# A change to a kernel

A Trainium2 kernel in raw Bass for eight cores. Each change is traced through the code before it is run; then its result is given, and at the end why.

## The inputs

From the reference program:

~~~python
kernel_name = 'mk_adaln_ffn_d2_seqx_r4_e9cbd0'
~~~

The reference program's inputs, by name, type and shape, before any split over the cores:

~~~text
x: float32 [64, 64, 1024]
cond_128: float32 [64, 128]
fside_S_0: float32 [64]
L0_cond_W0: float32 [128, 128]
L0_cond_b0: float32 [128]
L0_cond_W1: float32 [128, 128]
L0_cond_b1: float32 [128]
L0_cond_W2: float32 [128, 8]
L0_cond_b2: float32 [8]
L0_cond_weight: float32 [8, 64, 64, 1]
L0_cond_bias_k: float32 [8, 64]
L0_ffn_A: float32 [64, 16, 1024]
L0_ffn_B: float32 [64, 1024, 16]
L0_ffn_Wr: float32 [64, 1024]
L1_cond_weight: float32 [64, 16, 9]
L1_cond_c_weight: float32 [64, 128]
L1_ffn_qw: int32 [1024, 1024]
L1_ffn_sw: float32 []
L1_ffn_bias: float32 [1024]
~~~

## The kernel

This version passes the check below. Parts that the changes do not touch are left out, as marked.

~~~python
import numpy as np
import concourse.bass as bass
from concourse import mybir
from contextlib import ExitStack
NCORES = 8
def adaln_ffn_core(nc, x, xa, mlp, rowvec, mixk, wr, a1, an, b, q, conv_taps, sw, bias, out):
    f32, f32r, bf16, i32 = mybir.dt.float32, mybir.dt.float32r, mybir.dt.bfloat16, mybir.dt.int32
    ALU, ACT, AX = mybir.AluOpType, mybir.ActivationFunctionType, mybir.AxisListType
    P = 128
    T, _, L = x.shape
    NG, CG = 4, 16
    C = NG * CG
    BT = P // C
    NB = BT * T
    NK = rowvec.shape[1] - C - P - T
    ROWS = T * P
    E = HID = P
    LC = L // P
    KX = wr.shape[1] // LC
    JC = an.shape[0]
    R = JC * P // KX
    D = NO = L
    HALF = 512
    KH = JC // 2
    SCALING = 32.0 / R
    LOWEST = -3.4028234663852886e38
    PH = P // CG
    M = L // PH
    PAD = 4
    NQ = 2
    OG = C // NG
# ... lines 32 to 34 left out
    WK = 0
    CW = WK + C * NK
    OWN = CW + C
    DIAG = OWN + BT
    BIAS_K = DIAG + NK
    BIAS_OWN = BIAS_K + P
    MIXK = BIAS_OWN + NK
    with ExitStack() as ctx:
        base = -(-nc.sbuf_base // 64) * 64
        SIZE = {f32: 4, f32r: 4, i32: 4, bf16: 2}
        free = [base]
        def sb(name, shape, dt=f32, at=free):
            size = SIZE[dt]
            for n in shape[1:]:
                size *= n
            here = at[0]
            at[0] += -(-size // 32) * 32
            return nc.alloc_sbuf_tensor_at(name, shape, dt, offset=here)
        xb_at = [free[0]]
        xb = sb("xb", [P, T, L])
        xb_end = free[0]
        NRAW = 4
        raw_at = [free[0]]
        raw = [sb(f"raw{i}", [P, L]) for i in range(NRAW)]
        xt_at = [free[0]]
        hg_hi = sb("hg_hi", [P, JC, ROWS], f32r)
        hg_lo = sb("hg_lo", [P, JC, ROWS], f32r)
        xt_end = free[0]
        late_at = [free[0]]
# ... lines 64 to 72 left out
        slots4_at = [free[0]]
        x1_ph = sb("x1_ph", [P, PH, M])
        x1_ph_end = free[0]
        b_hi = sb("b_hi", [P, JC, D], f32r)
        b_hi_end = free[0]
        b_lo = sb("b_lo", [P, JC, D], bf16)
        b_lo_end = free[0]
        NLATE = 3
# ... lines 81 to 85 left out
        runs_at = [free[0]]
        runs = sb("runs", [P, BT * NG, M + 1])
        bias_bc = sb("bias_bc", [P, NO])
        g_t = sb("g_t", [P, ROWS])
        ctx_bc = sb("ctx_bc", [P, ROWS])
        agg_b = sb("agg_b", [P, T, P])
        rs_t = sb("rs_t", [P, JC])
        sw_bc = sb("sw_bc", [P, 1])
        ident = sb("ident", [P, P])
        assert free[0] <= nc.sbuf_usable_end
        x_hi = sb("x_hi", [P, LC, ROWS], f32r, xt_at)
        x_lo = sb("x_lo", [P, LC, ROWS], f32r, xt_at)
        assert xt_at[0] <= xt_end
        slots_at, slots2_at = [b_hi_end - JC * D * 4], [b_lo_end - JC * D * 2]
        slots = (raw + [sb(f"slot{i}", [P, L], f32, slots_at) for i in range(JC - NLATE)]
                 + [sb(f"slot{i}", [P, L], f32, slots2_at) for i in range(JC - NLATE, JC - NLATE + 2)]
                 + [sb(f"slot{i}", [P, L], f32, slots3_at) for i in range(JC - NLATE + 2, JC - NLATE + 4)]
                 + [sb(f"slot{JC - NLATE + 4}", [P, L], f32, slots4_at)])
        assert slots3_at[0] <= taps_end and slots4_at[0] <= x1_ph_end
# ... lines 105 to 107 left out
        runs_lo = sb("runs_lo", [P, BT * NG, M + 1], bf16, late_at)
        z = sb("z", [P, PH, P], f32, late_at)
        z_hi = [sb("z_hi0", [P, PH, P], f32r, late_at), sb("z_hi1", [P, PH, P], f32r, raw_at)]
        z_lo = [sb("z_lo0", [P, PH, P], f32r, late_at), sb("z_lo1", [P, PH, P], f32r, raw_at)]
        taps_raw = sb("taps_raw", [P, NQ, NG, P], f32, runs_at)
        assert late_at[0] <= late_end
        wr_parts = sb("wr_parts", [P, LC, 2 * KX], f32r, xb_at)
        wr_raw = sb("wr_raw", [P, LC, KX], f32, xb_at)
        bias_terms = sb("bias_terms", [P, T, P], f32, xb_at)
        bias_lo_at = [xb_at[0]]
        bias_lo = sb("bias_lo", [P, T, P], f32r, bias_lo_at)
        sc_t = sb("sc_t", [P, ROWS], f32, xb_at)
        agg_w = sb("agg_w", [P, T, P], f32, xb_at)
        prod = sb("prod", [P, 2, C, NK], f32, xb_at)
        assert xb_at[0] <= xb_end
        bias_hi = sb("bias_hi", [P, T, P], f32r, stage_at)
        ones_r = sb("ones_r", [P, P], f32r, stage_at)
        assert stage_at[0] <= stage_end
        mlp_sb = sb("mlp_sb", [P, NB + 2 * HID + 2 + NK], f32, early_at)
        mixk_sb = sb("mixk_sb", [P, MIXK], f32, early_at)
        rowvec_sb = sb("rowvec_sb", [NB, NK + C + P + T], f32, early_at)
        h_mlp = sb("h_mlp", [HID, 2, NB], f32, early_at)
        ones = sb("ones", [P, P], f32, early_at)
# ... lines 131 to 157 left out
        ctx_rows = nc.dram_tensor("ctx_rows", [NB, C], f32, kind="Internal").ap()
        x1_phases = nc.dram_tensor("x1_phases", [T, PH, P, M], f32, kind="Internal").ap()
        ps = ctx.enter_context(nc.psum_tensor("ps", [P, 8, HALF], f32))
        P0 = (0, 1, 2, 3)
        SC_T, SMALL, AGG_B = 4, 5, 7
        MLP, LOGITS, ATT, CTX = 0, 2 * NB, 2 * NB + NK, 2 * NB + (1 + T) * NK
        P1 = (6, 7, 0, 4)
        SC, RSW, G_T = 0, T * KX, 1
        MIX = ((2, 3, 4, 5), (6, 7, 0, 1), (6, 7, 0, 1), (6, 7, 0, 1))
        X1 = (2, 3)
        Z = (4, 6)
        Y = (0, 1)
        def sem(name):
            return ctx.enter_context(nc.semaphore(name))
        mlp_in, rowvec_in, mixk_in = sem("mlp_in"), sem("rowvec_in"), sem("mixk_in")
        x_in = [sem(f"x_in{t}") for t in range(T)]
        wr_in, taps_in, bias_in = sem("wr_in"), sem("taps_in"), sem("bias_in")
        raw_in = [sem(f"raw_in{i}") for i in range(len(slots))]
        zeroed, consts, filler_sb = sem("zeroed"), sem("consts"), sem("filler_sb")
# ... lines 177 to 182 left out
        mix_step, agg_w_sb, agg_hi_sb, agg_lo_sb = sem("mix_step"), sem("agg_w_sb"), sem("agg_hi_sb"), sem("agg_lo_sb")
        ones_r_sb, bias_hi_sb, bias_lo_sb = sem("ones_r_sb"), sem("bias_hi_sb"), sem("bias_lo_sb")
        bias_terms_sb, agg_b_ps, agg_b_sb = sem("bias_terms_sb"), sem("agg_b_ps"), sem("agg_b_sb")
        ctx_ps, ctx_sb, ctx_out, ctx_in = sem("ctx_ps"), sem("ctx_sb"), sem("ctx_out"), sem("ctx_in")
        b_own_step = sem("b_own_step")
        wr_hi_sb, wr_lo_sb, rsw_sb, rs_sb = sem("wr_hi_sb"), sem("wr_lo_sb"), sem("rsw_sb"), sem("rs_sb")
# ... lines 189 to 195 left out
        hg_hi_sb, hg_lo_sb = sem("hg_hi_sb"), sem("hg_lo_sb")
        x1_ps, x1_ph_sb, x1_sb, x1_bias = sem("x1_ps"), sem("x1_ph_sb"), sem("x1_sb"), sem("x1_bias")
        x1_phases_in = [sem(f"x1_phases_in{t}") for t in range(T)]
        runs_in = [sem(f"runs_in{t}") for t in range(T)]
# ... lines 200 to 203 left out
        LOADS = [(("xa", 0), 4), (("xa", 1), 5), (("xa", 2), 6), (("xa", 3), 7), (("xa", 4), 8), (("xa", 5), 9),
# ... lines 205 to 210 left out
        ORDER = [load for load, _ in LOADS]
        SLOT = dict(LOADS)
        SOURCE = {"xa": xa, "a1": a1, "an": an, "b": b, "q": q}
        def users(which, n):
            place = ORDER.index((which, n))
            return [load for load in ORDER[:place] if SLOT[load] == SLOT[which, n]]
        def raw_of(which, n):
            return slots[SLOT[which, n]]
        def raw_arrived(which, n):
            return raw_in[SLOT[which, n]], 16 * (len(users(which, n)) + 1)
        def upper(plane):
            return plane.bitcast(bf16).rearrange("p (n two) -> p n two", two=2)[:, :, 1]
        def a_lo_of(c):
            return a_lo[:, c, :]
        def a1_raw(c):
            return raw_of("a1", c // 2)[:, c % 2 * HALF:(c % 2 + 1) * HALF]
        def pair(t, half):
            at = MIX[t][2 * half]
            return ps[:, at:at + 2, :].rearrange("p k n -> p (k n)").rearrange("p (c u n) -> p c u n", u=2, n=P)
        block = ctx.enter_context(nc.Block())
        @block.sync
        def _(sp):
            def raw_free(which, n):
                if which == "xa":
                    sp.wait_ge(x_lo_sb, n + 1)
                    sp.wait_ge(a0_lo_sb, n + 1)
                elif which == "a1":
                    sp.wait_ge(a1_lo_sb, 2 * n + 2)
                elif which == "an":
                    sp.wait_ge(rs_sb, n + 1)
                elif which == "b":
                    sp.wait_ge(b_lo_sb, n + 1)
                else:
                    sp.wait_ge(q_sb, n + 1)
            def load(which, n):
                if users(which, n):
                    raw_free(*users(which, n)[-1])
                slot = SLOT[which, n]
                dst = slots[slot][:, :]
                sp.dma_start(dst.bitcast(i32) if which == "q" else dst, SOURCE[which][n, :, :]).then_inc(raw_in[slot], 16)
            load("xa", 0)
            load("xa", 1)
            load("xa", 2)
            sp.dma_start(mixk_sb[:, :], mixk).then_inc(mixk_in, 16)
            load("xa", 3)
            load("xa", 4)
            sp.dma_start(wr_raw[:, :, :].rearrange("p c k -> p (c k)"), wr).then_inc(wr_in, 16)
            for c in range(5, LC):
                load("xa", c)
            for n in range(LC // 2):
                load("a1", n)
# ... lines 262 to 274 left out
            sp.wait_ge(rsw_sb, 1)
            sp.wait_ge(agg_b_ps, 1)
            sp.dma_start(xb[:, 1, :], x[1, :, :]).then_inc(x_in[1], 16)
            sp.wait_ge(sc_ps, 1)
# ... lines 279 to 283 left out
            sp.dma_start(taps_raw[:, :, :, :].rearrange("p q g n -> p (q g n)"), conv_taps).then_inc(taps_in, 16)
            sp.dma_start(sw_bc[:, :], sw.broadcast_to([P, 1])).then_inc(bias_in, 16)
            sp.dma_start(bias_bc[:, :], bias.broadcast_to([P, NO])).then_inc(bias_in, 16)
            sp.dma_start(ctx_bc[:, :], ctx_rows.rearrange("(one b) o -> one (b o)", one=1)
                         .broadcast_to([P, NB * C])).then_inc(ctx_in, 16)
            for n in range(LC):
                load("q", n)
            def to_runs(t):
                sp.wait_ge(x1_ph_sb, 2 * (t + 1))
                sp.dma_start(x1_phases[t].rearrange("h r m -> r h m"), x1_ph[:, :, :]).then_inc(x1_phases_in[t], 16)
                if t == 0:
                    sp.wait_ge(runs_zeroed, 2)
                else:
                    sp.wait_ge(runs_lo_sb, BT * t)
                sp.wait_ge(x1_phases_in[t], 16)
                for lo, m0 in ((0, 1), (PAD, 0)):
                    sp.dma_start(runs[lo * CG:(lo + PAD) * CG, :, m0:m0 + M],
                                 x1_phases[t, PAD - lo:2 * PAD - lo, :, :].rearrange("h (c a) m -> (h c) a m", c=CG)).then_inc(runs_in[t], 16)
            def store(t):
                for h in range(2):
                    sp.wait_ge(y_sb, 2 * t + h + 1)
                    hs = slice(h * HALF, (h + 1) * HALF)
                    sp.dma_start(out[t, :, hs], xb[:, t, hs]).then_inc(y_out, 16)
            for t in range(T):
                to_runs(t)
# ... lines 309 to 312 left out
        def _(pool):
            pool.memset(ident[:, :], 0.0).then_inc(zeroed, 1)
            pool.wait_ge(zeroed, 1)
            pool.affine_select(out=ident[:, :], in_=ident[:, :], compare_op=ALU.not_equal, fill=1.0,
                               base=0, pattern=[[-1, P]], channel_multiplier=1).then_inc(consts, 1)
            pool.memset(ones[:, :], 1.0).then_inc(consts, 1)
            def add_bias(t):
                pool.wait_ge(x1_sb, 2 * (t + 1))
                pool.tensor_tensor(xb[:, t, :], xb[:, t, :], bias_bc[:, :], ALU.add).then_inc(x1_bias, 1)
            pool.wait_ge(mixk_in, 16)
            pool.wait_ge(att_own_sb, 2)
            pool.tensor_tensor(bias_terms[:, :, :], mixk_sb[:, BIAS_K:BIAS_K + P].unsqueeze(1).broadcast_to([P, T, P]),
                               att_own[:, :].unsqueeze(2).broadcast_to([P, T, P]), ALU.mult).then_inc(bias_terms_sb, 1)
            pool.wait_ge(bias_in, 32)
            for t in range(T):
                add_bias(t)
        @block.scalar
        def _(act):
            act.dma_start(mlp_sb[:, :], mlp).then_inc(mlp_in, 16)
            act.dma_start(rowvec_sb[:, :], rowvec).then_inc(rowvec_in, 16)
            act.wait_ge(consts, 1)
            act.activation(warm[:, :], ident[:, 0:1], ACT.Gelu)
            act.wait_ge(mlp_in, 16)
            for n, at in enumerate((B0, B1)):
                act.wait_ge(hid_ps, n + 1)
                act.activation(h_mlp[:, n, :], ps[:, SMALL, MLP + n * NB:MLP + (n + 1) * NB], ACT.Gelu,
                               bias=mlp_sb[:, at:at + 1]).then_inc(hid_sb, 1)
            def xa_lead(c):
                act.wait_ge(*raw_arrived("xa", c))
                act.activation(x_hi[:, c, :], raw_of("xa", c)[:, 0:ROWS], ACT.Copy).then_inc(x_hi_sb, 1)
                if c >= 1:
                    act.activation(a_hi[:, c, :], raw_of("xa", c)[:, ROWS:ROWS + HALF], ACT.Copy).then_inc(a0_hi_sb, 1)
            def a_lead(c):
                if c < LC - 1:
                    act.wait_ge(step_ps, c + 1)
                else:
                    act.wait_ge(p_ps, T)
                act.wait_ge(*raw_arrived("a1", c // 2))
                act.activation(a_hi[:, c, :], a1_raw(c), ACT.Copy).then_inc(a1_hi_sb, 1)
            def row_sum(n):
                act.wait_ge(*raw_arrived("an", n))
                act.activation(raw_of("an", n)[:, :], raw_of("an", n)[:, :], ACT.Copy,
                               accum_out=rs_t[:, n:n + 1]).then_inc(rs_sb, 1)
            def p_lead(half, t):
                act.wait_ge(p_ps, T * half + t + 1)
                act.activation(p_hi[:, t, half * HALF:(half + 1) * HALF], ps[:, (P0, P1)[half][t], :],
                               ACT.Copy).then_inc(p_hi_sb, 1)
            def agg_lead(t):
                act.wait_ge(agg_w_sb, t + 1)
                act.activation(agg_hl[:, t, 0, :], agg_w[:, t, :], ACT.Copy).then_inc(agg_hi_sb, 1)
            def b_lead(n):
                act.wait_ge(*raw_arrived("b", n))
                if n == 0:
                    act.wait_ge(a1_lo_sb, LC)
                elif n <= 4:
                    act.wait_ge(rs_sb, n)
                if n >= JC - NLATE:
                    act.wait_ge(sc_ps, 1)
                act.activation(b_hi[:, n, :], raw_of("b", n)[:, :], ACT.Copy).then_inc(b_hi_sb, 1)
            def q_float(n):
                act.wait_ge(*raw_arrived("q", n))
                act.activation(q_hi[:, n, :], raw_of("q", n)[:, :].bitcast(i32), ACT.Copy).then_inc(q_sb, 1)
            def hg_lead(t, half):
                act.wait_ge(hg_sb, 2 * t + half + 1)
                act.activation(hg_hi[:, half * KH:(half + 1) * KH, t * P:(t + 1) * P], stage[:, half, :, :],
                               ACT.Copy).then_inc(hg_hi_sb, 1)
            def runs_lead(t):
                act.wait_ge(runs_in[t], 32)
                if t >= 1:
                    act.wait_ge(conv_ps, BT * t)
                for bt in range(BT):
                    gs = slice(bt * NG, (bt + 1) * NG)
                    act.activation(runs_hi[:, gs, :], runs[:, gs, :], ACT.Copy).then_inc(runs_hi_sb, 1)
            def z_lead(t):
                act.wait_ge(z_sb, BT * (t + 1))
                if t >= 2:
                    act.wait_ge(y_ps, 2 * (t - 1))
                for h in range(2):
                    hs = slice(h * PH // 2, (h + 1) * PH // 2)
                    act.activation(z_hi[t % 2][:, hs, :], z[:, hs, :], ACT.Copy).then_inc(z_hi_sb, 1)
            xa_lead(0)
            xa_lead(1)
# ... lines 395 to 400 left out
            act.wait_ge(wr_in, 16)
            act.activation(wr_parts[:, :, 0:KX], wr_raw[:, :, :], ACT.Copy).then_inc(wr_hi_sb, 1)
            xa_lead(5)
            xa_lead(6)
            xa_lead(7)
            act.wait_ge(consts, 2)
            act.activation(ones_r[:, :], ones[:, :], ACT.Copy).then_inc(ones_r_sb, 1)
            act.wait_ge(bias_terms_sb, 1)
            act.activation(bias_hi[:, :, :], bias_terms[:, :, :], ACT.Copy).then_inc(bias_hi_sb, 1)
            a_lead(0)
            a_lead(1)
            a_lead(2)
            agg_lead(0)
            a_lead(3)
            a_lead(4)
            agg_lead(1)
            act.wait_ge(agg_b_ps, 1)
            act.activation(agg_b[:, :, :].rearrange("p t n -> p (t n)"), ps[:, AGG_B, :], ACT.Copy).then_inc(agg_b_sb, 1)
            a_lead(5)
            row_sum(0)
            agg_lead(2)
            row_sum(1)
            a_lead(6)
            row_sum(2)
            agg_lead(3)
            act.wait_ge(sc_t_ps, 1)
            act.activation(sc_t[:, :], ps[:, SC_T, :], ACT.Copy).then_inc(sc_t_sb, 1)
            row_sum(3)
            a_lead(7)
            for t in range(T):
                p_lead(0, t)
            b_lead(0)
            row_sum(4)
            row_sum(5)
            p_lead(1, 0)
            row_sum(6)
            act.wait_ge(gate_step, 2)
            act.activation(s_exp, s_exp, ACT.Exp).then_inc(gate_exp, 1)
            row_sum(7)
            b_lead(1)
            b_lead(2)
# ... lines 442 to 446 left out
            act.wait_ge(g_t_ps, 1)
            act.activation(g_t[:, :], ps[:, G_T, :], ACT.Copy).then_inc(g_t_sb, 1)
            b_lead(6)
            hg_lead(0, 0)
            hg_lead(0, 1)
            b_lead(7)
            p_lead(1, 3)
            hg_lead(1, 0)
            hg_lead(1, 1)
            act.wait_ge(b_lo_sb, JC)
            act.wait_ge(taps_in, 16)
            act.activation(taps[:, :, :, 0, :], taps_raw[:, :, :, :], ACT.Copy).then_inc(taps_hi_sb, 1)
            act.wait_ge(p_ps, 2 * T)
            act.wait_ge(h_ps, 8)
            for n in range(LC):
                q_float(n)
            hg_lead(2, 0)
            hg_lead(2, 1)
            hg_lead(3, 0)
            hg_lead(3, 1)
            act.wait_ge(h_ps, 4 * T)
            for t in range(T):
                runs_lead(t)
                z_lead(t)
        @block.vector
        def _(dve):
            dve.memset(filler[:, :], 1.0).then_inc(filler_sb, 1)
            def xa_rest(c):
                dve.wait_ge(x_hi_sb, c + 1)
                dve.tensor_tensor(x_lo[:, c, :], raw_of("xa", c)[:, 0:ROWS], x_hi[:, c, :].bitcast(f32),
                                  ALU.subtract).then_inc(x_lo_sb, 1)
                if c == 0:
                    dve.wait_ge(a0_first_sb, 1)
                else:
                    dve.wait_ge(a0_hi_sb, c)
                dve.tensor_tensor(a_lo_of(c), raw_of("xa", c)[:, ROWS:ROWS + HALF], a_hi[:, c, :].bitcast(f32),
                                  ALU.subtract).then_inc(a0_lo_sb, 1)
            def a_rest(c):
                dve.wait_ge(a1_hi_sb, c + 1)
                dve.tensor_tensor(a_lo_of(c), a1_raw(c), a_hi[:, c, :].bitcast(f32), ALU.subtract).then_inc(a1_lo_sb, 1)
            def mix_terms(t):
                kernels = mixk_sb[:, WK:WK + C * NK].rearrange("p (o k) -> p o k", k=NK)
                dve.tensor_tensor(prod[:, t % 2, :, :], kernels, att[:, t, :].unsqueeze(1).broadcast_to([P, C, NK]),
                                  ALU.mult).then_inc(mix_step, 1)
            def mix_sum(t):
                dve.wait_ge(mix_step, 2 * t + 1)
                dve.tensor_reduce(agg_sum[:, t % 2, :], prod[:, t % 2, :, :], AX.X, ALU.add).then_inc(mix_step, 1)
                dve.wait_ge(mix_step, 2 * t + 2)
                dve.tensor_tensor(agg_w[:, t, :].rearrange("p (c b g) -> p c b g", b=BT, g=NG),
                                  agg_sum[:, t % 2, :].rearrange("p (c g) -> p c g", g=NG).unsqueeze(2).broadcast_to([P, CG, BT, NG]),
                                  mixk_sb[:, OWN:OWN + BT].unsqueeze(1).unsqueeze(3).broadcast_to([P, CG, BT, NG]),
                                  ALU.mult).then_inc(agg_w_sb, 1)
            def agg_rest(t):
                dve.wait_ge(agg_hi_sb, t + 1)
                dve.tensor_tensor(agg_hl[:, t, 1, :], agg_w[:, t, :], agg_hl[:, t, 0, :].bitcast(f32),
                                  ALU.subtract).then_inc(agg_lo_sb, 1)
            def p_rest(half, t):
                ks = slice(half * HALF, (half + 1) * HALF)
                dve.wait_ge(p_hi_sb, T * half + t + 1)
                dve.tensor_tensor(p_lo[:, t, ks], ps[:, (P0, P1)[half][t], :], p_hi[:, t, ks].bitcast(f32),
                                  ALU.subtract).then_inc(p_lo_sb, 1)
            def gated_sum(t):
                for half in range(2):
                    if t >= 1:
                        dve.wait_ge(hg_lo_sb, 2 * (t - 1) + half + 1)
                    dve.wait_ge(h_ps, 4 * t + 2 * half + 2)
                    for c in range(KH):
                        n = half * KH + c
                        last = dve.scalar_tensor_tensor(out=stage[:, half, c, :], in0=agg_b[:, t, :], scalar=rs_t[:, n:n + 1],
                                                        in1=pair(t, half)[:, c, 0, :], op0=ALU.mult, op1=ALU.add)
                    last.then_inc(h_lead, 1)
                for half in range(2):
                    dve.wait_ge(h_lead, 2 * t + half + 1)
                    dve.tensor_tensor(stage[:, half, :, :], pair(t, half)[:, :, 1, :], stage[:, half, :, :],
                                      ALU.add).then_inc(h_sum, 1)
            def gated(t):
                ts = slice(t * P, (t + 1) * P)
                for half in range(2):
                    dve.wait_ge(h_sum, 2 * t + half + 1)
                    dve.tensor_tensor(stage[:, half, :, :], stage[:, half, :, :],
                                      g_t[:, ts].unsqueeze(1).broadcast_to([P, KH, P]), ALU.mult).then_inc(hg_sb, 1)
            def hg_rest(t):
                for half in range(2):
                    cs, ts = slice(half * KH, (half + 1) * KH), slice(t * P, (t + 1) * P)
                    dve.wait_ge(hg_hi_sb, 2 * t + half + 1)
                    dve.tensor_tensor(hg_lo[:, cs, ts], stage[:, half, :, :], hg_hi[:, cs, ts].bitcast(f32),
                                      ALU.subtract).then_inc(hg_lo_sb, 1)
            def b_rest(n):
                dve.wait_ge(b_hi_sb, n + 1)
                if n == JC - NLATE:
                    dve.wait_ge(g_t_ps, 1)
                dve.tensor_tensor(b_lo[:, n, :], raw_of("b", n)[:, :], b_hi[:, n, :].bitcast(f32),
                                  ALU.subtract).then_inc(b_lo_sb, 1)
            def x1_half(t, h):
                xs = xb[:, t, h * HALF:(h + 1) * HALF]
                dve.wait_ge(x1_ps, 2 * t + h + 1)
                dve.wait_ge(x_in[t], 16)
                if t >= 1 and h == 0:
                    dve.wait_ge(x1_phases_in[t - 1], 16)
                dve.scalar_tensor_tensor(out=x1_ph[:, :, h * HALF // PH:(h + 1) * HALF // PH].rearrange("p h m -> p m h"),
                                         in0=ps[:, X1[h], :].rearrange("p (m h) -> p m h", h=PH), scalar=SCALING,
                                         in1=xs.rearrange("p (m h) -> p m h", h=PH),
                                         op0=ALU.mult, op1=ALU.add).then_inc(x1_ph_sb, 1)
                dve.scalar_tensor_tensor(out=xs, in0=ps[:, X1[h], :], scalar=SCALING, in1=xs,
                                         op0=ALU.mult, op1=ALU.add).then_inc(x1_sb, 1)
            def runs_rest(t):
                for bt in range(BT):
                    gs = slice(bt * NG, (bt + 1) * NG)
                    dve.wait_ge(runs_hi_sb, BT * t + bt + 1)
                    dve.tensor_tensor(runs_lo[:, gs, :], runs[:, gs, :], runs_hi[:, gs, :].bitcast(f32),
                                      ALU.subtract).then_inc(runs_lo_sb, 1)
            def z_sum(t):
                for bt in range(BT):
                    n = BT * t + bt
                    parts = ps[:, Z[bt]:Z[bt] + 2, :].rearrange("p k n -> p (k n)").rearrange(
                        "p (g q h o) -> p q g h o", g=NG, q=2, h=PH)
                    zs = z[:, :, :].rearrange("p h (o b g) -> p b g h o", b=BT, g=NG)[:, bt, :, :, :]
                    add = ctx_bc[:, n * C:(n + 1) * C].rearrange("p (g o) -> p g o", g=NG).unsqueeze(2).broadcast_to(
                        [P, NG, PH, OG])
                    dve.wait_ge(conv_ps, n + 1)
                    if t >= 1 and bt == 0:
# ... lines 568 to 571 left out
            def z_rest(t):
                for h in range(2):
                    hs = slice(h * PH // 2, (h + 1) * PH // 2)
                    dve.wait_ge(z_hi_sb, 2 * t + h + 1)
                    dve.tensor_tensor(z_lo[t % 2][:, hs, :], z[:, hs, :], z_hi[t % 2][:, hs, :].bitcast(f32),
                                      ALU.subtract).then_inc(z_lo_sb, 1)
            def result(t):
                dve.wait_ge(x1_bias, t + 1)
                for h in range(2):
                    xs = xb[:, t, h * HALF:(h + 1) * HALF]
                    dve.wait_ge(y_ps, 2 * t + h + 1)
                    dve.scalar_tensor_tensor(out=xs, in0=ps[:, Y[h], :], scalar=sw_bc[:, 0:1], in1=xs,
                                             op0=ALU.mult, op1=ALU.add).then_inc(y_sb, 1)
            dve.wait_ge(*raw_arrived("xa", 0))
            dve.tensor_copy(a_hi[:, 0, :], raw_of("xa", 0)[:, ROWS:ROWS + HALF]).then_inc(a0_first_sb, 1)
            xa_rest(0)
            dve.wait_ge(rowvec_in, 16)
            dve.wait_ge(logits_ps, 1)
            dve.tensor_tensor(l_exp[:, :], ps[0:NB, SMALL, LOGITS:LOGITS + NK], rowvec_sb[:, B2:B2 + NK], ALU.add).then_inc(soft, 1)
            dve.wait_ge(soft, 1)
            dve.tensor_reduce(l_max[:, :], l_exp[:, :], AX.X, ALU.max).then_inc(soft, 1)
# ... lines 593 to 621 left out
            dve.wait_ge(ctx_ps, 1)
            dve.tensor_tensor(ctx_own[:, :], ps[0:NB, SMALL, CTX:CTX + C], rowvec_sb[:, FSIDE:FSIDE + C], ALU.add).then_inc(ctx_sb, 1)
            xa_rest(6)
            mix_terms(0)
            xa_rest(7)
            mix_sum(0)
            mix_terms(1)
            dve.wait_ge(bias_hi_sb, 1)
            dve.tensor_tensor(bias_lo[:, :, :], bias_terms[:, :, :], bias_hi[:, :, :].bitcast(f32), ALU.subtract).then_inc(bias_lo_sb, 1)
            a_rest(0)
            a_rest(1)
# ... lines 633 to 693 left out
            p_rest(1, 1)
            dve.wait_ge(agg_b_sb, 1)
            dve.wait_ge(rs_sb, JC)
            gated_sum(0)
            b_rest(2)
            b_rest(3)
            p_rest(1, 2)
            dve.wait_ge(g_t_sb, 1)
            gated(0)
            hg_rest(0)
            b_rest(4)
            b_rest(5)
            p_rest(1, 3)
            b_rest(6)
            b_rest(7)
            gated_sum(1)
            gated(1)
            hg_rest(1)
            dve.wait_ge(taps_hi_sb, 1)
            dve.tensor_tensor(taps[:, :, :, 1, :], taps_raw[:, :, :, :], taps[:, :, :, 0, :].bitcast(f32),
                              ALU.subtract).then_inc(taps_lo_sb, 1)
            dve.wait_ge(taps_lo_sb, 1)
            dve.memset(runs[0:PAD * CG, :, 0:1], 0.0).then_inc(runs_zeroed, 1)
            dve.memset(runs[PAD * CG:P, :, M:M + 1], 0.0).then_inc(runs_zeroed, 1)
            dve.wait_ge(bias_in, 32)
            dve.wait_ge(ctx_in, 16)
            x1_half(0, 0)
            x1_half(0, 1)
            gated_sum(2)
            gated(2)
            hg_rest(2)
            x1_half(1, 0)
            x1_half(1, 1)
            gated_sum(3)
            gated(3)
            hg_rest(3)
            runs_rest(0)
            x1_half(2, 0)
            x1_half(2, 1)
            z_sum(0)
            z_rest(0)
            runs_rest(1)
            x1_half(3, 0)
            x1_half(3, 1)
            z_sum(1)
            z_rest(1)
# ... lines 740 to 750 left out
        def _(pe):
            def keep_clock(n):
                for _ in range(n):
                    pe.matmul(ps[:, P1[0], :], filler[:, 0:P], filler[:, :], start=True, stop=True)
            def hidden_part(bank, c, t, part, first, final):
                w, v = (x_hi, x_lo, x_hi)[part], (a_hi[:, c, :], upper(a_hi[:, c, :]), a_lo_of(c))[part]
                w = w[:, c, t * P:(t + 1) * P]
                if part >= 1:
                    w = upper(w)
                return pe.matmul(ps[:, bank, :], w, v,
                                 start=(first and part == 0), stop=(final and part == 2))
            def step(c):
                for part in range(3):
                    if part == 0:
                        pe.wait_ge(x_hi_sb, c + 1)
                        if c == 0:
                            pe.wait_ge(a0_first_sb, 1)
                        else:
                            pe.wait_ge(a0_hi_sb, c)
                    elif part == 1:
                        pe.wait_ge(x_lo_sb, c + 1)
                    else:
                        pe.wait_ge(a0_lo_sb, c + 1)
                    for t in range(T):
                        last = hidden_part(P0[t], c, t, part, c == 0, c == LC - 1)
                        if c == LC - 1 and part == 2:
                            last.then_inc(p_ps, 1)
                if c < LC - 1:
                    last.then_inc(step_ps, 1)
            def rest_of(t, chunks):
                for c in chunks:
                    if t == 0:
                        pe.wait_ge(a1_lo_sb, c + 1)
                    hidden_part(P1[t], c, t, 0, c == 0, False)
                for c in chunks:
                    hidden_part(P1[t], c, t, 1, False, False)
                    last = hidden_part(P1[t], c, t, 2, False, c == LC - 1)
                if chunks[-1] == LC - 1:
                    last.then_inc(p_ps, 1)
            def scores_t(c):
                for part, v in enumerate((x_hi, x_lo)):
                    last = pe.matmul(ps[:, SC_T, :], wr_parts[:, c, :], v[:, c, :],
                                     start=(c == 0 and part == 0), stop=(c == LC - 1 and part == 1))
                if c == LC - 1:
                    last.then_inc(sc_t_ps, 1)
            def mixed(t):
                for odd in range(2):
                    at = odd * 2 * P
                    for n in range(odd, JC, 2):
                        pe.matmul(ps[:, MIX[t][n // 2], at:at + 2 * P], p_hi[:, t, n * P:(n + 1) * P],
                                  agg_hl[:, t, :, :].rearrange("p u n -> p (u n)"), start=True, stop=False)
                    for n in range(odd, JC, 2):
                        last = pe.matmul(ps[:, MIX[t][n // 2], at:at + P], p_lo[:, t, n * P:(n + 1) * P], upper(agg_hl[:, t, 0, :]),
                                         start=False, stop=True)
                        if odd == 1:
                            last.then_inc(h_ps, 1)
            def project(t):
                ts = slice(t * P, (t + 1) * P)
                def lead(h, c):
                    hs = slice(h * HALF, (h + 1) * HALF)
                    pe.matmul(ps[:, X1[h], :], hg_hi[:, c, ts], b_hi[:, c, hs], start=(c == 0), stop=False)
                def rest(h, c):
                    hs = slice(h * HALF, (h + 1) * HALF)
                    pe.matmul(ps[:, X1[h], :], upper(hg_lo[:, c, ts]), upper(b_hi[:, c, hs]), start=False, stop=False)
                    return pe.matmul(ps[:, X1[h], :], upper(hg_hi[:, c, ts]), b_lo[:, c, hs], start=False, stop=(c == JC - 1))
                for h in range(2):
                    if t >= 1:
                        pe.wait_ge(x1_sb, 2 * (t - 1) + h + 1)
                    for c in range(JC):
                        if h == 0 and c % KH == 0:
                            pe.wait_ge(hg_hi_sb, 2 * t + c // KH + 1)
                        if h == 0 and t == 0:
                            pe.wait_ge(b_hi_sb, c + 1)
                        lead(h, c)
                    if t >= 1:
                        if h == 0:
                            pe.wait_ge(hg_lo_sb, 2 * t + 2)
                        for c in range(JC):
                            last = rest(h, c)
                        last.then_inc(x1_ps, 1)
                if t == 0:
                    pe.wait_ge(hg_lo_sb, 2)
                    for h in range(2):
                        for c in range(JC):
                            if h == 0:
                                pe.wait_ge(b_lo_sb, c + 1)
                            last = rest(h, c)
                        last.then_inc(x1_ps, 1)
            def convolve(t):
                for bt in range(BT):
                    pe.wait_ge(runs_lo_sb, BT * t + bt + 1)
                    if t >= 1:
                        pe.wait_ge(z_sb, BT * (t - 1) + bt + 1)
                    def lead(g, s):
                        at = g % 2 * 2 * P
                        return pe.matmul(ps[:, Z[bt] + g // 2, at:at + 2 * P], runs_hi[:, bt * NG + g, s:s + M],
                                         taps[:, s, g, :, :].rearrange("p u n -> p (u n)"), start=(s == 0), stop=(s == NQ - 1))
                    def rest(g, s):
                        at = g % 2 * 2 * P
                        pe.matmul(ps[:, Z[bt] + g // 2, at:at + P], runs_lo[:, bt * NG + g, s:s + M], upper(taps[:, s, g, 0, :]),
                                  start=False, stop=False)
                    for pair_of in ((0, 2), (1, 3)):
                        for g in pair_of:
                            lead(g, 0)
                        for g in pair_of:
                            for s in range(NQ):
                                rest(g, s)
                        for g in pair_of:
                            last = lead(g, 1)
                    last.then_inc(conv_ps, 1)
            def quantized(t):
                for h in range(2):
                    hs = slice(h * HALF, (h + 1) * HALF)
                    if t >= 1:
                        pe.wait_ge(y_sb, 2 * (t - 1) + h + 1)
                    for c in range(LC):
                        if h == 0 and c % (LC // 2) == 0:
                            pe.wait_ge(z_hi_sb, 2 * t + c // (LC // 2) + 1)
                        pe.matmul(ps[:, Y[h], :], z_hi[t % 2][:, c, :], q_hi[:, c, hs], start=(c == 0), stop=False)
                    for c in range(LC):
                        if h == 0 and c % (LC // 2) == 0:
                            pe.wait_ge(z_lo_sb, 2 * t + c // (LC // 2) + 1)
                        last = pe.matmul(ps[:, Y[h], :], upper(z_lo[t % 2][:, c, :]), upper(q_hi[:, c, hs]),
                                         start=False, stop=(c == LC - 1))
                    last.then_inc(y_ps, 1)
            pe.wait_ge(filler_sb, 1)
            keep_clock(5)
            pe.wait_ge(mlp_in, 16)
            pe.matmul(ps[:, SMALL, MLP:MLP + NB], mlp_sb[:, W0:W0 + HID], mlp_sb[:, EMB:EMB + NB], start=True, stop=True).then_inc(hid_ps, 1)
            pe.wait_ge(hid_sb, 1)
            pe.matmul(ps[:, SMALL, MLP + NB:MLP + 2 * NB], mlp_sb[:, W1:W1 + HID], h_mlp[:, 0, :], start=True, stop=True).then_inc(hid_ps, 1)
            keep_clock(2)
            pe.wait_ge(hid_sb, 2)
            pe.matmul(ps[0:NB, SMALL, LOGITS:LOGITS + NK], h_mlp[:, 1, :], mlp_sb[:, W2:W2 + NK], start=True, stop=True).then_inc(logits_ps, 1)
            keep_clock(3)
            step(0)
            step(1)
            step(2)
            step(3)
            pe.wait_ge(mixk_in, 16)
            pe.matmul(ps[0:NB, SMALL, CTX:CTX + C], mlp_sb[:, EMB:EMB + NB], mixk_sb[:, CW:CW + C], start=True, stop=True).then_inc(ctx_ps, 1)
            pe.wait_ge(rowvec_in, 16)
            pe.wait_ge(l_of_sb, 1)
            pe.matmul(ps[:, SMALL, ATT:ATT + T * NK], rowvec_sb[:, SEL:SEL + P], l_of[:, :, :].rearrange("p t k -> p (t k)"),
                      start=True, stop=True).then_inc(att_ps, 1)
            step(4)
            step(5)
            pe.wait_ge(ones_r_sb, 1)
            pe.wait_ge(bias_hi_sb, 1)
            pe.matmul(ps[:, AGG_B, :], ones_r[:, :], bias_hi[:, :, :].rearrange("p t n -> p (t n)"), start=True, stop=False)
            pe.wait_ge(bias_lo_sb, 1)
            pe.matmul(ps[:, AGG_B, :], ones_r[:, :], bias_lo[:, :, :].rearrange("p t n -> p (t n)"),
                      start=False, stop=True).then_inc(agg_b_ps, 1)
            pe.wait_ge(wr_lo_sb, 1)
            for c in range(4):
                scores_t(c)
            step(6)
            for c in range(4, LC):
                pe.wait_ge(x_lo_sb, c + 1)
                scores_t(c)
            step(7)
            pe.wait_ge(consts, 1)
            pe.wait_ge(sc_t_sb, 1)
            for t in range(T):
                last = pe.transpose(ps[:, SC_T, t * P:(t + 1) * P], sc_t[:, t * P:(t + 1) * P], ident[:, :])
            last.then_inc(s_pre_ps, 1)
            rest_of(0, range(0, LC // 2))
            pe.wait_ge(hid_sb, 2)
            pe.wait_ge(att_sb, 1)
            pe.wait_ge(ctx_sb, 1)
            pe.wait_ge(rsw_sb, 1)
            pe.wait_ge(s_pre_sb, 1)
            pe.wait_ge(agg_w_sb, T)
            pe.matmul(ps[:, SMALL, RSW:RSW + KX], ones[:, :], rsw[:, :], start=True, stop=True)
            for t in range(T):
                at = SC + t * KX
                last = pe.matmul(ps[:, SMALL, at:at + KX], agg_w[:, t, :], s_pre[:, t, :], start=True, stop=True)
            last.then_inc(sc_ps, 1)
            rest_of(0, range(LC // 2, LC))
            rest_of(1, range(LC))
            pe.wait_ge(agg_lo_sb, T)
            pe.wait_ge(p_lo_sb, T + 1)
            pe.wait_ge(gate_step, 1)
            mixed(0)
            rest_of(2, range(LC))
            pe.wait_ge(gates_sb, 1 + P // KX)
            for t in range(T):
                last = pe.transpose(ps[:, G_T, t * P:(t + 1) * P], gates[:, t, :, :].rearrange("p u k -> p (u k)"), ident[:, :])
            last.then_inc(g_t_ps, 1)
# ... lines 940 to 946 left out
            pe.wait_ge(h_sum, 4)
            pe.wait_ge(p_lo_sb, 2 * T)
            mixed(2)
            project(1)
            pe.wait_ge(h_sum, 6)
            mixed(3)
            project(2)
            pe.wait_ge(taps_lo_sb, 1)
            pe.wait_ge(h_sum, 8)
            convolve(0)
            project(3)
            convolve(1)
            pe.wait_ge(q_sb, LC)
            quantized(0)
            convolve(2)
            quantized(1)
            convolve(3)
            quantized(2)
            quantized(3)
def kernel(x, cond_128, fside_S_0, L0_cond_W0, L0_cond_b0, L0_cond_W1, L0_cond_b1, L0_cond_W2, L0_cond_b2,
# ... lines 967 to 970 left out
    P = 128
    x = np.asarray(x)
    batches, C, L = x.shape
    NB = batches // NCORES
    T = NB * C // P
    LC = L // P
    cond = np.asarray(cond_128)
    A, B, Wr, q = np.asarray(L0_ffn_A), np.asarray(L0_ffn_B), np.asarray(L0_ffn_Wr), np.asarray(L1_ffn_qw)
    KX, R, D = A.shape
    JC = KX * R // P
    NK = L0_cond_bias_k.shape[0]
    HALF = JC * P // 2
# ... lines 983 to 987 left out
    PH = L // P
    qt = q.reshape(q.shape[0], P, PH).transpose(2, 1, 0)
    w = np.asarray(L1_cond_weight)
    CO, CG, TAPS = w.shape
    NG, BT = C // CG, P // C
# ... lines 993 to 1012 left out
    rowvec = np.concatenate([np.tile(np.asarray(L0_cond_b2), (NB, 1)), np.tile(np.asarray(fside_S_0), (NB, 1)),
# ... lines 1014 to 1025 left out
        mlp = np.concatenate([cond[mine].T, np.asarray(L0_cond_W0), np.asarray(L0_cond_b0)[:, None],
                              np.asarray(L0_cond_W1), np.asarray(L0_cond_b1)[:, None], np.asarray(L0_cond_W2)], 1)
# ... lines 1028 to 1032 left out
    aps = {name: nc.dram_tensor(name, v.shape, mybir.dt.from_np(v.dtype), kind="ExternalInput").ap()
           for name, v in inputs[0].items()}
    out = nc.dram_tensor("out", (T, P, L), mybir.dt.float32, kind="ExternalOutput").ap()
# ... lines 1036 to 1039 left out
~~~

## The check

Each version is built for the chip and then run in the instruction-level simulator with its race detector on. The run must end, and the outputs must be finite and agree with the reference within bounds. A version can fail by a data race, a semaphore race, a deadlock, NaN or inf, wrong values, a read of memory that it has not written, or a refusal by the build. The simulator fills memory that was never written with NaN and refuses most reads of bytes that still belong to an earlier tile.

## Change 1, to the kernel above

~~~diff
--- before.py
+++ after.py
@@ -92,6 +92,7 @@
         rs_t = sb("rs_t", [P, JC])
         sw_bc = sb("sw_bc", [P, 1])
         ident = sb("ident", [P, P])
+        bias_lo = sb("bias_lo", [P, T, P], f32r)
         assert free[0] <= nc.sbuf_usable_end
         x_hi = sb("x_hi", [P, LC, ROWS], f32r, xt_at)
         x_lo = sb("x_lo", [P, LC, ROWS], f32r, xt_at)
@@ -114,8 +115,6 @@
         wr_parts = sb("wr_parts", [P, LC, 2 * KX], f32r, xb_at)
         wr_raw = sb("wr_raw", [P, LC, KX], f32, xb_at)
         bias_terms = sb("bias_terms", [P, T, P], f32, xb_at)
-        bias_lo_at = [xb_at[0]]
-        bias_lo = sb("bias_lo", [P, T, P], f32r, bias_lo_at)
         sc_t = sb("sc_t", [P, ROWS], f32, xb_at)
         agg_w = sb("agg_w", [P, T, P], f32, xb_at)
         prod = sb("prod", [P, 2, C, NK], f32, xb_at)
@@ -164,7 +163,8 @@
         P1 = (6, 7, 0, 4)
         SC, RSW, G_T = 0, T * KX, 1
         MIX = ((2, 3, 4, 5), (6, 7, 0, 1), (6, 7, 0, 1), (6, 7, 0, 1))
-        X1 = (2, 3)
+        X1 = ((2, 3), (4, 5), (2, 3), (2, 3))
+        X1_USER = (None, None, 0, 2)
         Z = (4, 6)
         Y = (0, 1)
         def sem(name):
@@ -248,7 +248,9 @@
                 slot = SLOT[which, n]
                 dst = slots[slot][:, :]
                 sp.dma_start(dst.bitcast(i32) if which == "q" else dst, SOURCE[which][n, :, :]).then_inc(raw_in[slot], 16)
+            sp.dma_start(mlp_sb[:, :], mlp).then_inc(mlp_in, 16)
             load("xa", 0)
+            sp.dma_start(rowvec_sb[:, :], rowvec).then_inc(rowvec_in, 16)
             load("xa", 1)
             load("xa", 2)
             sp.dma_start(mixk_sb[:, :], mixk).then_inc(mixk_in, 16)
@@ -328,8 +330,6 @@
                 add_bias(t)
         @block.scalar
         def _(act):
-            act.dma_start(mlp_sb[:, :], mlp).then_inc(mlp_in, 16)
-            act.dma_start(rowvec_sb[:, :], rowvec).then_inc(rowvec_in, 16)
             act.wait_ge(consts, 1)
             act.activation(warm[:, :], ident[:, 0:1], ACT.Gelu)
             act.wait_ge(mlp_in, 16)
@@ -414,8 +414,6 @@
             a_lead(3)
             a_lead(4)
             agg_lead(1)
-            act.wait_ge(agg_b_ps, 1)
-            act.activation(agg_b[:, :, :].rearrange("p t n -> p (t n)"), ps[:, AGG_B, :], ACT.Copy).then_inc(agg_b_sb, 1)
             a_lead(5)
             row_sum(0)
             agg_lead(2)
@@ -429,6 +427,8 @@
             a_lead(7)
             for t in range(T):
                 p_lead(0, t)
+            act.wait_ge(agg_b_ps, 1)
+            act.activation(agg_b[:, :, :].rearrange("p t n -> p (t n)"), ps[:, AGG_B, :], ACT.Copy).then_inc(agg_b_sb, 1)
             b_lead(0)
             row_sum(4)
             row_sum(5)
@@ -458,10 +458,12 @@
             act.activation(taps[:, :, :, 0, :], taps_raw[:, :, :, :], ACT.Copy).then_inc(taps_hi_sb, 1)
             act.wait_ge(p_ps, 2 * T)
             act.wait_ge(h_ps, 8)
-            for n in range(LC):
+            for n in range(4):
                 q_float(n)
             hg_lead(2, 0)
             hg_lead(2, 1)
+            for n in range(4, LC):
+                q_float(n)
             hg_lead(3, 0)
             hg_lead(3, 1)
             act.wait_ge(h_ps, 4 * T)
@@ -544,10 +546,10 @@
                 if t >= 1 and h == 0:
                     dve.wait_ge(x1_phases_in[t - 1], 16)
                 dve.scalar_tensor_tensor(out=x1_ph[:, :, h * HALF // PH:(h + 1) * HALF // PH].rearrange("p h m -> p m h"),
-                                         in0=ps[:, X1[h], :].rearrange("p (m h) -> p m h", h=PH), scalar=SCALING,
+                                         in0=ps[:, X1[t][h], :].rearrange("p (m h) -> p m h", h=PH), scalar=SCALING,
                                          in1=xs.rearrange("p (m h) -> p m h", h=PH),
                                          op0=ALU.mult, op1=ALU.add).then_inc(x1_ph_sb, 1)
-                dve.scalar_tensor_tensor(out=xs, in0=ps[:, X1[h], :], scalar=SCALING, in1=xs,
+                dve.scalar_tensor_tensor(out=xs, in0=ps[:, X1[t][h], :], scalar=SCALING, in1=xs,
                                          op0=ALU.mult, op1=ALU.add).then_inc(x1_sb, 1)
             def runs_rest(t):
                 for bt in range(BT):
@@ -709,18 +711,18 @@
             gated_sum(1)
             gated(1)
             hg_rest(1)
+            dve.wait_ge(bias_in, 32)
+            dve.wait_ge(ctx_in, 16)
+            x1_half(0, 0)
+            x1_half(0, 1)
+            gated_sum(2)
+            gated(2)
             dve.wait_ge(taps_hi_sb, 1)
             dve.tensor_tensor(taps[:, :, :, 1, :], taps_raw[:, :, :, :], taps[:, :, :, 0, :].bitcast(f32),
                               ALU.subtract).then_inc(taps_lo_sb, 1)
             dve.wait_ge(taps_lo_sb, 1)
             dve.memset(runs[0:PAD * CG, :, 0:1], 0.0).then_inc(runs_zeroed, 1)
             dve.memset(runs[PAD * CG:P, :, M:M + 1], 0.0).then_inc(runs_zeroed, 1)
-            dve.wait_ge(bias_in, 32)
-            dve.wait_ge(ctx_in, 16)
-            x1_half(0, 0)
-            x1_half(0, 1)
-            gated_sum(2)
-            gated(2)
             hg_rest(2)
             x1_half(1, 0)
             x1_half(1, 1)
@@ -808,14 +810,14 @@
                 ts = slice(t * P, (t + 1) * P)
                 def lead(h, c):
                     hs = slice(h * HALF, (h + 1) * HALF)
-                    pe.matmul(ps[:, X1[h], :], hg_hi[:, c, ts], b_hi[:, c, hs], start=(c == 0), stop=False)
+                    pe.matmul(ps[:, X1[t][h], :], hg_hi[:, c, ts], b_hi[:, c, hs], start=(c == 0), stop=False)
                 def rest(h, c):
                     hs = slice(h * HALF, (h + 1) * HALF)
-                    pe.matmul(ps[:, X1[h], :], upper(hg_lo[:, c, ts]), upper(b_hi[:, c, hs]), start=False, stop=False)
-                    return pe.matmul(ps[:, X1[h], :], upper(hg_hi[:, c, ts]), b_lo[:, c, hs], start=False, stop=(c == JC - 1))
+                    pe.matmul(ps[:, X1[t][h], :], upper(hg_lo[:, c, ts]), upper(b_hi[:, c, hs]), start=False, stop=False)
+                    return pe.matmul(ps[:, X1[t][h], :], upper(hg_hi[:, c, ts]), b_lo[:, c, hs], start=False, stop=(c == JC - 1))
                 for h in range(2):
-                    if t >= 1:
-                        pe.wait_ge(x1_sb, 2 * (t - 1) + h + 1)
+                    if t >= 2:
+                        pe.wait_ge(x1_sb, 2 * X1_USER[t] + h + 1)
                     for c in range(JC):
                         if h == 0 and c % KH == 0:
                             pe.wait_ge(hg_hi_sb, 2 * t + c // KH + 1)
@@ -877,12 +879,13 @@
             keep_clock(5)
             pe.wait_ge(mlp_in, 16)
             pe.matmul(ps[:, SMALL, MLP:MLP + NB], mlp_sb[:, W0:W0 + HID], mlp_sb[:, EMB:EMB + NB], start=True, stop=True).then_inc(hid_ps, 1)
+            keep_clock(1)
             pe.wait_ge(hid_sb, 1)
             pe.matmul(ps[:, SMALL, MLP + NB:MLP + 2 * NB], mlp_sb[:, W1:W1 + HID], h_mlp[:, 0, :], start=True, stop=True).then_inc(hid_ps, 1)
             keep_clock(2)
             pe.wait_ge(hid_sb, 2)
             pe.matmul(ps[0:NB, SMALL, LOGITS:LOGITS + NK], h_mlp[:, 1, :], mlp_sb[:, W2:W2 + NK], start=True, stop=True).then_inc(logits_ps, 1)
-            keep_clock(3)
+            keep_clock(4)
             step(0)
             step(1)
             step(2)
@@ -895,12 +898,6 @@
                       start=True, stop=True).then_inc(att_ps, 1)
             step(4)
             step(5)
-            pe.wait_ge(ones_r_sb, 1)
-            pe.wait_ge(bias_hi_sb, 1)
-            pe.matmul(ps[:, AGG_B, :], ones_r[:, :], bias_hi[:, :, :].rearrange("p t n -> p (t n)"), start=True, stop=False)
-            pe.wait_ge(bias_lo_sb, 1)
-            pe.matmul(ps[:, AGG_B, :], ones_r[:, :], bias_lo[:, :, :].rearrange("p t n -> p (t n)"),
-                      start=False, stop=True).then_inc(agg_b_ps, 1)
             pe.wait_ge(wr_lo_sb, 1)
             for c in range(4):
                 scores_t(c)
@@ -914,6 +911,12 @@
             for t in range(T):
                 last = pe.transpose(ps[:, SC_T, t * P:(t + 1) * P], sc_t[:, t * P:(t + 1) * P], ident[:, :])
             last.then_inc(s_pre_ps, 1)
+            pe.wait_ge(ones_r_sb, 1)
+            pe.wait_ge(bias_hi_sb, 1)
+            pe.matmul(ps[:, AGG_B, :], ones_r[:, :], bias_hi[:, :, :].rearrange("p t n -> p (t n)"), start=True, stop=False)
+            pe.wait_ge(bias_lo_sb, 1)
+            pe.matmul(ps[:, AGG_B, :], ones_r[:, :], bias_lo[:, :, :].rearrange("p t n -> p (t n)"),
+                      start=False, stop=True).then_inc(agg_b_ps, 1)
             rest_of(0, range(0, LC // 2))
             pe.wait_ge(hid_sb, 2)
             pe.wait_ge(att_sb, 1)
@@ -927,6 +930,7 @@
                 last = pe.matmul(ps[:, SMALL, at:at + KX], agg_w[:, t, :], s_pre[:, t, :], start=True, stop=True)
             last.then_inc(sc_ps, 1)
             rest_of(0, range(LC // 2, LC))
+            pe.wait_ge(agg_b_sb, 1)
             rest_of(1, range(LC))
             pe.wait_ge(agg_lo_sb, T)
             pe.wait_ge(p_lo_sb, T + 1)
@@ -953,6 +957,7 @@
             project(2)
             pe.wait_ge(taps_lo_sb, 1)
             pe.wait_ge(h_sum, 8)
+            pe.wait_ge(x1_sb, 4)
             convolve(0)
             project(3)
             convolve(1)
~~~

### Trace

1. The hunks, in order:
   - `bias_lo` gets its own SBUF place after `ident` (4·128·4 = 2048 bytes) and loses its place in the `xb` area.
   - `X1` becomes per-token: banks (2,3), (4,5), (2,3), (2,3), with `X1_USER`.
   - The `mlp` and `rowvec` DMAs move from ACT to SP.
   - ACT copies `agg_b` after the four `p_lead(0, t)`.
   - `q_float` splits into 0..3 and 4..7 around `hg_lead(2, ...)`.
   - `x1_half` and `project` use `X1[t][h]`, and `project` waits only for t >= 2.
   - DVE runs `x1_half(0)`, `gated_sum(2)`, `gated(2)` before the taps split and the `runs` memsets.
   - `keep_clock` gains two bank-6 matmuls.
   - The AGG_B matmuls (bank 7) move after the `sc_t` transposes.
   - PE gains `wait_ge(agg_b_sb, 1)` before `rest_of(1)` and `wait_ge(x1_sb, 4)` before `convolve(0)`.

2. `bias_lo`. The old `bias_lo_at = [xb_at[0]]` was a copied cursor, so `sc_t` started on the same bytes, and removing it shifts nothing. The scores output fills 128 partitions from `2 * KX` columns, so KX = 64. `wr_parts` is then 0..4095 of `xb`, `wr_raw` 4096..6143, `bias_terms` 6144..8191, and `sc_t` starts at 8192. Could ACT's `sc_t` copy, which no longer follows `agg_b_ps`, overwrite a live operand? The late AGG_B matmuls read `ones_r`, `bias_hi` and the new `bias_lo`, none of them there. DVE writes `bias_lo` under `bias_lo_sb` before PE reads it. The SBUF total cannot be formed because lines 64 to 72 and 81 to 85 are left out; the growth is 2 KiB.

3. The other AGG_B operands live in the stage area. Its printed later writer is `gated_sum(0)`, behind `dve.wait_ge(agg_b_sb, 1)`, which follows both matmuls. `x[1]` lands on `xb` bytes 4096..8191, over `bias_terms`. SP still waits for `agg_b_ps`, reached only after `bias_hi_sb` and `bias_lo_sb`, so both reads are over.

4. Bank 7. `P1[1]` is 7, so `rest_of(1)` would overwrite AGG_B while ACT reads it. The added `pe.wait_ge(agg_b_sb, 1)` stands directly before `rest_of(1)`. Between the AGG_B matmuls and that wait, PE writes banks 6 and 5. The PSUM page of the Trainium skill makes even disjoint columns of one bank and quadrant collide, but these are other banks.

5. Does that wait close a cycle? ACT reaches the copy after `row_sum(3)`, `a_lead(7)` and `p_lead(0, 0..3)`. `a_lead(7)` needs `p_ps` 4 and the last `p_lead` needs 4, both from `step(7)`, already issued. If `an` 3 depends on SP passing `sc_ps`, PE produces `sc_ps` before the new wait.
   - The reverse direction: AGG_B now needs `sc_t_sb`, and ACT runs `row_sum(0..2)` before it. Between SP's waits for `agg_b_ps` and `sc_ps` only the `x[1]` DMA is printed.
   - In the passing version `sc_ps` already depended on `row_sum(2)` through `sc_t_sb`, so loads `an` 0..2 cannot stand behind the `sc_ps` wait. They precede the `agg_b_ps` wait. The chain has no cycle.

6. The initial DMAs keep destinations and increments of 16 on `mlp_in` and `rowvec_in`. PE and ACT wait for `mlp_in`; DVE and PE wait for `rowvec_in`. SP issues them with no wait ahead. The extra `keep_clock` matmuls write bank 6 long before `rest_of(0)` restarts it, while ACT reads bank 5.

7. `project(0)` uses banks 2,3 as before. `project(1)` writes 4,5 with no `x1_sb` wait. Who used them last?
   - `mixed(0)` filled 2..5 and `gated_sum(0)` read them. PE passed `h_sum` 4, counting both halves of t = 0 and 1.
   - `rest_of(3)` uses bank 4. ACT reads it in `p_lead(1, 3)`, DVE in `p_rest(1, 3)`. PE waits for `p_lo_sb` 8 before `mixed(2)`, and that DVE read itself waits for `p_hi_sb` 8.
   - `mixed(2)` writes 6,7,0,1. The bank 5 scores were overwritten already at `mixed(0)`.
   Every reader is over. `hg_hi_sb` 3 and 4 and `hg_lo_sb` 4 still gate the operands.

8. `project(2)` has `X1_USER` 0, so it waits for `x1_sb` 1 then 2, exactly the reads of banks 2 and 3 by `x1_half(0)`. `project(3)` has user 2 and waits for 5 and 6, the reads of `x1_half(2)`. `x1_half(1)` reads `X1[1]` after `x1_ps` 3 and 4, matching the writer.

9. `convolve(0)` writes 4,5 for bt 0 and 6,7 for bt 1. Banks 4,5 hold token 1's projection. `pe.wait_ge(x1_sb, 4)` counts both halves of tokens 0 and 1. DVE issues `x1_half(1, 1)` before `gated_sum(3)`, and PE already waits for `h_sum` 8, so the new wait adds no dependency that could cycle. Later convolutions wait for `z_sb`; part of `z_sum` is left out, but the diff leaves it alone.

10. The DVE reorder. `x1_half(0, 0)` now writes `x1_ph` before the `taps_hi_sb` wait. `x1_ph` shares bytes with the last slot: could a raw read still be live? `x1_ps` 1 comes from `project(0)`, which waits `b_hi_sb` and `b_lo_sb` up to 8. All row sums precede `b_lead(1)` on ACT, and DVE has passed `rs_sb` 8. The xa and a1 reads feed earlier products. A q load in that slot was not held off by the old taps wait either, since ACT splits taps before `q_float(0)`, so the reorder removes no guard for it.

11. Taps and runs. `taps_raw` lies over `runs`; the memsets still follow `taps_lo_sb` 1, and SP still needs `runs_zeroed` 2 before filling `runs`. ACT's taps copy needs `b_lo_sb` 8 and `taps_in`, not `gated(2)`, so DVE's wait after `gated(2)` ends. `x1_half(1, 0)` needs `x1_phases_in[0]`, which SP sends before its `runs_zeroed` wait.

12. The q split. Suppose SP blocks in `load("q", 7)` until an early `q_float`. Even if it needed `q_float(4)`, ACT gets there after `hg_lead(2, 1)`, which needs `hg_sb` 6 from `gated(2)`. `gated_sum(2)` needs `h_ps` 12 and `hg_lo_sb` 4, and before it DVE waits `bias_in` and `ctx_in`, whose DMAs SP issues before any q load. Only the later `x1_half(1, 0)` needs SP past the q loads. Thus ACT proceeds, SP proceeds, then DVE. `q_hi` chunks 4..7 are only written later, and `quantized(0)` waits for `q_sb` 8.

13. ACT's instructions freed from the old `agg_b_ps` wait write `a_hi` (guarded by `step_ps`), raw slots, `agg_hl`, `sc_t` and `p_hi`. None is an AGG_B operand under the printed allocations.

14. No fault was found. The riskiest new access is token 1's projection in banks 4,5, closed at its start by `p_lo_sb` 8 with `h_sum` 4 and at its end by `pe.wait_ge(x1_sb, 4)`. The remaining doubt is the unprinted SBUF total and hidden aliases. The forecast is that the version passes.

Verdict before the run: it passes the check (chance of passing: 88 in 100).

### Result

The version passed the check. It also gave the right result on a Trainium2 chip.

## Why change 1 passed

A near version read memory that it had not written, or went out of bounds:

~~~text
RuntimeError: Attempt to read data for sbuf tensor bias_lo_98 (id: 55) accessed memory that's potentially conflicting with
  - sc_t_99 (line 52, 
~~~

From that version to this one:

~~~diff
--- before.py
+++ after.py
@@ -93,4 +93,5 @@
         sw_bc = sb("sw_bc", [P, 1])
         ident = sb("ident", [P, P])
+        bias_lo = sb("bias_lo", [P, T, P], f32r)
         assert free[0] <= nc.sbuf_usable_end
         x_hi = sb("x_hi", [P, LC, ROWS], f32r, xt_at)
@@ -115,6 +116,4 @@
         wr_raw = sb("wr_raw", [P, LC, KX], f32, xb_at)
         bias_terms = sb("bias_terms", [P, T, P], f32, xb_at)
-        bias_lo_at = [xb_at[0]]
-        bias_lo = sb("bias_lo", [P, T, P], f32r, bias_lo_at)
         sc_t = sb("sc_t", [P, ROWS], f32, xb_at)
         agg_w = sb("agg_w", [P, T, P], f32, xb_at)
~~~

It holds because `bias_lo` now has its own 2048 bytes, from `bias_lo = sb("bias_lo", [P, T, P], f32r)` after `ident`. In the near version `bias_lo_at = [xb_at[0]]` copied the cursor without advancing `xb_at`, so `bias_lo` and `sc_t` both covered bytes 8192 to 10239 of `xb`.

The passing kernel could share them. PE issued both AGG_B matmuls before `scores_t`, and ACT waited for `agg_b_ps` before the `sc_t` copy. With the change, PE reads `bias_lo` only after `pe.wait_ge(sc_t_sb, 1)` and the four transposes. By then ACT's `act.activation(sc_t[:, :], ...)` has written the shared bytes. The message names exactly this pair: a read of `bias_lo_98` conflicting with `sc_t_99`. The only lines that differ are the place of `bias_lo`. The rule comes from the message and the check's text: the simulator refuses most reads of bytes that still belong to another tile.

The late matmuls also bring bank 7 close to its next writer, `rest_of(1)` with `P1[1]` = 7. The added `pe.wait_ge(agg_b_sb, 1)` keeps ACT's copy of AGG_B ahead of it. A version without that wait was not run. The near version on a chip was not run either; from the code, the second matmul would likely use score data as its operand.

The trace in hindsight. The forecast was right. Step 2 decided it: it compared `bias_lo` with `sc_t` at byte 8192 and found the new place separate. Steps 3 to 5 closed the late AGG_B operands, bank 7 and the ACT/PE cycle.

Step 12, "Only the later `x1_half(1, 0)` needs SP past the q loads", is false. `runs_rest(0)` needs it through `runs_in[0]`, and `x1_half(2, 0)` and `x1_half(3, 0)` wait for `x1_phases_in[1]` and `[2]`.

Step 13, "`a_hi` (guarded by `step_ps`)", is false for `a_lead(7)`, which waits for `p_ps` 4. Its list of writes also omits `rs_t`, which `row_sum` writes through `accum_out`; `rs_t` has its own place and is no AGG_B operand.

Step 10 rests on the left-out slot table, and step 3 on the unprinted place of `stage`. The result settles the unformed SBUF total and shows no fault from hidden aliases in this run.

To carry over. When a matmul moves later in a queue, check which buffer shares its operand's bytes through a copied allocation cursor and whether that buffer's writer now runs first. Check the same for the next writer of its PSUM bank.
